# A change to a kernel

A Trainium2 kernel in raw Bass. Each change is traced through the code before it is run; then its result is given, and at the end why.

## The inputs

The reference program's inputs, by name, type and shape:

~~~text
L0_attn_x: float32 [2, 1024, 128]
L0_attn_ln_w: float32 [128]
L0_attn_ln_b: float32 [128]
L0_attn_qkv_w: float32 [384, 128]
L0_attn_qkv_b: float32 [384]
L0_attn_out_w: float32 [128, 128]
L0_attn_out_b: float32 [128]
L0_ffn_w_gate: float32 [352, 128]
L0_ffn_w_up: float32 [352, 128]
L0_ffn_w_down: float32 [128, 352]
L1_attn_gamma: float32 [1, 1, 128]
L1_attn_beta: float32 [1, 1, 128]
L1_attn_w_qkv: float32 [128, 384]
L1_attn_w_out: float32 [128, 128]
L1_attn_b_out: float32 [128]
L1_ffn_router_w: float32 [160, 128]
L1_ffn_expert_bias: float32 [160]
L1_ffn_w_gate: float32 [160, 64, 128]
L1_ffn_w_down: float32 [160, 128, 64]
L1_ffn_w_gate_shared: float32 [64, 128]
L1_ffn_w_down_shared: float32 [128, 64]
~~~

## The kernel

This version passes the check below. Parts that the changes do not touch are left out, as marked.

~~~python
import concourse.bass as bass
from concourse import mybir
from contextlib import ExitStack
F32 = mybir.dt.float32
F32R = mybir.dt.float32r
F16 = mybir.dt.float16
BF16 = mybir.dt.bfloat16
I32 = mybir.dt.int32
ALU = mybir.AluOpType
ACT = mybir.ActivationFunctionType
AX = mybir.AxisListType
P = 128
def two_block_layer_kernel(
    nc, x, ln_w, ln_b, qkv_w, qkv_b, out_w, out_b, w_gate, w_up, w_down,
    gamma, beta, w_qkv1, w_out1, b_out1, router_w, expert_bias, e_gate, e_down,
    sh_gate, sh_down, out,
):
    B, N, D = x.shape
    T = B * N
    NT = T // P
    NB = N // P
    GT = 4
    NG = NT // GT
    CH = 512
    NC = T // CH
    CB = N // CH
    H0, HD0 = 16, 8
    HG = 4
    NHG = H0 // HG
    NBH = B * NHG
    SCALE0 = float(HD0) ** 0.5
    I0 = w_gate.shape[0]
    FP, FA = 88, I0 // 88
    BLK = 16
    GRID_MAX = 6.0
    MAGIC = 1.5 * 2.0 ** 22
    TIE_DOWN = 1.0 - 2.0 ** -22
    H1, HD1 = 4, 32
    SCALE1 = float(HD1) ** -0.5
    NE, INTER, _ = e_gate.shape
    NP = NE // 2
    ROUTED_SCALE = 2.5
    HALF = T // 2
    NE2 = NE - P
    EPS = 1e-5
    assert D == P and T % CH == 0 and P < NE <= 2 * P and 2 * INTER == P and HD1 * H1 == P
    es = ExitStack()
    with es:
        def sb(name, shape, dt, stack=es):
            return stack.enter_context(nc.sbuf_tensor(name, shape, dt))
        def sem(name):
            return es.enter_context(nc.semaphore(name))
        PS = es.enter_context(nc.psum_tensor("PS", [P, 8, 512], F32))
        def bank(k):
            return PS[:, k, :]
        ident = sb("ident", [P, P], F32)
        ident16 = sb("ident16", [P, P], F16)
        identr = sb("identr", [P, P], F32R)
        X = sb("X", [P, NT, D], F32)
        XN = sb("XN", [P, NT, D], F32)
        Hn = sb("Hn", [P, NT, D], F32)
        HT = sb("HT", [P, T], F32)
# ... lines 63 to 84 left out
        shdT = sb("shdT", [P, P], F32)
        ph0 = ExitStack()
        qkvT = sb("qkvT", [P, 3 * D], F32, ph0)
        ss = sb("ss", [P, 2, GT * 32], F32, ph0)
        rt = sb("rt", [P, 2, GT * 32], F32, ph0)
        rn = sb("rn", [P, 2, GT * 32], F32, ph0)
        rw = sb("rw", [P, GT * 32], F32, ph0)
        V = sb("V", [P, NBH, NB, HG * HD0], F32, ph0)
        QT = sb("QT", [P, NHG, N], F16, ph0)
        KT = sb("KT", [P, NHG, N], F16, ph0)
        VS = sb("VS", [P, 2, NB, HG, 32], F32, ph0)
        rden = sb("rden", [P, 2, GT * HG], F32, ph0)
        guT = sb("guT", [P, 2, I0], F32, ph0)
        qy = sb("qy", [P, GT * I0], F32, ph0)
        qe = sb("qe", [P, GT * I0], F32, ph0)
        qs = sb("qs", [P, 128], F32, ph0)
        qi = sb("qi", [P, 128], F32, ph0)
        K4 = sb("K4", [P, 2, GT, H0, 4, HD0], F16, ph0)
        gu_raw = sb("gu_raw", [FP, 2 * FA, D], F32, ph0)
        dn_raw = sb("dn_raw", [P, I0], F32, ph0)
        Gs = sb("Gs", [P, 2, I0], F32, ph0)
        pre = ExitStack()
        qkvw_raw = sb("qkvw_raw", [P, 3, D], F32, pre)
        outw_raw = sb("outw_raw", [P, D], F32, pre)
        QK0 = sb("QK0", [P, 2, GT * 32, HD0], F32, pre)
        pre.close()
        NE_SLOTS = 8
        E = sb("E", [P, NE_SLOTS, 1024], F32, ph0)
        OS = sb("OS", [P, 2, CH], F32, ph0)
        outT = sb("outT", [P, D], F32, ph0)
        AO = sb("AO", [P, B, NB, NHG, HG * HD0], F32, ph0)
        dnT = sb("dnT", [FP, FA, P], F32, ph0)
        pre = ExitStack()
        QK1 = sb("QK1", [P, 2, GT * 32, HD0], F32, pre)
        HL = sb("HL", [P, 2, GT, 2, H0, 2, HD0], F16, pre)
        Q4 = sb("Q4", [P, 2, GT, H0, 4, HD0], F16, pre)
        pre.close()
        HF = sb("HF", [P, NT, I0], F32, ph0)
        hT = sb("hT", [FP, 2, FA, P], F32, ph0)
        aoT = sb("aoT", [P, 2, P], F32, ph0)
        ph0.close()
        QK = [QK0[:, 0], QK0[:, 1], QK1[:, 0], QK1[:, 1]]
        XQ, XQT = Hn, HT
        SQ = [a[:, 0:GT * 32 * HD0].rearrange("p (h d) -> p h d", d=HD0) for a in (qy, qe)]
        ph1 = ExitStack()
        XH = sb("XH", [P, T], F32R, ph1)
        XL = sb("XL", [P, T], F32R, ph1)
        EK = sb("EK", [P, B, N], F32, ph1)
# ... lines 133 to 146 left out
        CWT = sb("CWT", [P, 2, T], F32, ph1)
        CWB = sb("CWB", [P, 2, 2, HALF], F32, ph1)
        SHS = sb("SHS", [P, 2, CH], F32, ph1)
# ... lines 150 to 155 left out
        SI = sb("SI", [P, 2, CH], F32, ph1)
        HM = sb("HM", [P, 4, CH], F32, ph1)
        HH = sb("HH", [P, 4, CH], F32R, ph1)
        HLo = sb("HLo", [P, 4, CH], F32R, ph1)
        MT = sb("MT", [P, T], F32, ph1)
        ph1.close()
        names = (
            "ident_dve bh_act bl_dve ld_x0 ld_x1 ld_x2 ld_x3 ld_attn ld_ffn ld_l1 consts "
            "wT_pe wT_act var_dve sd_act r1_dve xn_pool h_dve hT_pe hT_act qkv_pe qkv_act ss_dve rt_act k4_dve "
            "qkT_pe qkT_act qkT_dve fw_dve fw_pe fw_act xq_dve xqT_pe xqT_dve gu_pe silu_act hf_dve hq_dve "
            "vs_pool qk_pe exp_act av_pe oc_dve oT_pe ao_dve shd_zero "
            "ffT_pe ffT_act ff_pe x1_dve "
            "w2T_pe w2T_act xT_pe xH_act xL_dve h1_pe h1_act rt_pe pr_act cp_dve ct_pe ct_act "
# ... lines 169 to 172 left out
        S = {n: sem(n) for n in names}
        ld_x = [S[f"ld_x{g}"] for g in range(NG)]
        cw_dram = nc.dram_tensor("combine_weights", [NE, T], F32).ap()
# ... lines 176 to 181 left out
        def load_gate(eng, j, q):
            eng.dma_start(wg_raw[:, q, :], one(eg_v, j, "o p h -> (o p) h")).then_inc(S[f"wgl{q}"], 16)
        def load_down(eng, j, q):
            eng.dma_start(wd_raw[:, q, :].rearrange("p (e i) -> p e i", e=2),
                          one(ed_v, j, "o h e i -> (o h) e i")).then_inc(S[f"wdl{q}"], 16)
        def logits(r):
            return bank(4 + r % 2)[:, 0:2 * NE].rearrange("p (t e) -> p t e", t=2)
        def load_combine(eng, j, q, half):
            c = slice(HALF * half, HALF * half + HALF)
            for e in range(2):
                row = cw_dram[bass.ds(j * 2 + e, 1), c]
                eng.dma_start(CWB[INTER * e:INTER * e + INTER, q, half, :], row.broadcast_to([INTER, HALF]))\
                   .then_inc(S[f"cwl{q}{half}"], 16)
        def one(a, j, form):
            return a[bass.ds(j, 1)].rearrange(form)
        AHEAD = 4
        STEPS = 2 * NC
        def by_act(t):
            return min(t, GT) + max(t - GT + 1, 0) // 2
        def by_dve(t):
            return t - by_act(t)
        def by_act_tiles(t0, t1):
            return [t for t in range(t0, t1) if t < GT or t % 2 == 0]
        GRP = NHG * CB
        STEPS0 = GRP * NB
        @block.sync
        def _(sp):
            for g in range(NG):
                sp.dma_start(X[:, GT * g:GT * g + GT, :], x_t[:, GT * g:GT * g + GT, :]).then_inc(ld_x[g], 16)
            sp.dma_start(qkvw_raw[:, :, :], qkv_w.rearrange("(a p) h -> p a h", p=P)).then_inc(S["ld_attn"], 16)
            sp.dma_start(outw_raw[:, :], out_w).then_inc(S["ld_attn"], 16)
            for n, a in enumerate((ln_w, ln_b)):
                sp.dma_start(cols[:, n:n + 1], col(a)).then_inc(S["ld_attn"], 16)
            sp.dma_start(qkvb[:, :], qkv_b.partition_broadcast(P)).then_inc(S["ld_attn"], 16)
            sp.dma_start(outb[:, :], out_b.partition_broadcast(P)).then_inc(S["ld_attn"], 16)
            for n, a in enumerate((w_gate, w_up)):
                sp.dma_start(gu_raw[:, FA * n:FA * n + FA, :], a.rearrange("(a p) h -> p a h", p=FP))\
                  .then_inc(S["ld_ffn"], 16)
            sp.dma_start(dn_raw[:, :], w_down).then_inc(S["ld_ffn"], 16)
            for n, a in enumerate((gamma, beta)):
                sp.dma_start(cols[:, 2 + n:3 + n], a.rearrange("a b d -> d (a b)")).then_inc(S["ld_l1"], 16)
            sp.dma_start(outb1[:, :], b_out1.partition_broadcast(P)).then_inc(S["ld_l1"], 16)
            sp.dma_start(ebias[:, :], expert_bias.partition_broadcast(P)).then_inc(S["ld_l1"], 16)
            sp.dma_start(w1[:, :], w_qkv1).then_inc(S["ld_l1"], 16)
            sp.dma_start(wo1[:, :], w_out1).then_inc(S["ld_l1"], 16)
            sp.dma_start(rt_raw[:, :, :], router_w.rearrange("(a p) h -> p a h", p=80)).then_inc(S["ld_l1"], 16)
            sp.dma_start(shg_raw[:, :], sh_gate).then_inc(S["ld_l1"], 16)
            sp.dma_start(shd_raw[:, :], sh_down).then_inc(S["ld_l1"], 16)
            sp.wait_ge(S["x1_dve"], NT)
            for q in range(2):
                load_gate(sp, q, q)
                load_down(sp, q, q)
            for half in range(2):
                c = slice(HALF * half, HALF * half + HALF)
                sp.wait_ge(S["ct_act"], NT // 4 * (half + 1))
                sp.dma_start(cw_dram[0:P, c], CWT[:, 0, c]).then_inc(S[f"cws{half}"], 16)
                sp.dma_start(cw_dram[P:NE, c], CWT[0:NE2, 1, c]).then_inc(S[f"cws{half}"], 16)
            for half in range(2):
                sp.wait_ge(S[f"cws{half}"], 32)
                for q in range(2):
                    load_combine(sp, q, q, half)
            with sp.Fori(0, NP // 2 - 1) as i:
                for q in range(2):
                    j = i * 2 + (2 + q)
                    sp.wait_ge(S["wg_pe"], i * 2 + (1 + q))
                    load_gate(sp, j, q)
                    sp.wait_ge(S["m_dve"], i * STEPS + (NC * q + NC // 2))
                    load_combine(sp, j, q, 0)
                    sp.wait_ge(S["wg_pe"], i * 2 + (2 + q))
                    load_down(sp, j, q)
                    sp.wait_ge(S["m_dve"], i * STEPS + (NC * q + NC))
                    load_combine(sp, j, q, 1)
            for g in range(NG):
                sp.wait_ge(S["fo_dve"], g + 1)
                sp.dma_start(out_t[:, GT * g:GT * g + GT, :], X[:, GT * g:GT * g + GT, :]).then_inc(S["stored"], 16)
            sp.wait_ge(S["stored"], 16 * NG)
        @block.gpsimd
        def _(pool):
            nc.gpsimd.memset(ident[:, :], 0.0)
            pool.drain()
            nc.gpsimd.affine_select(out=ident[:, :], in_=ident[:, :], compare_op=ALU.not_equal, fill=1.0,
                                    base=0, pattern=[[-1, P]], channel_multiplier=1).then_inc(S["consts"], 1)
            nc.gpsimd.memset(shdT[:, :], 0.0).then_inc(S["shd_zero"], 1)
            nc.gpsimd.memset(VS[:, :, :, :, :], 0.0)
            pool.drain()
            nc.gpsimd.memset(VS[:, :, :, :, HD0:HD0 + 1], 1.0)
            def stage_v(n, s):
                nc.gpsimd.tensor_copy(
                    VS[:, s, :, :, 0:HD0],
                    V[:, n, :, :].rearrange("p k (c d) -> p k c d", c=HG)).then_inc(S["vs_pool"], 1)
            pool.wait_ge(S["qkv_act"], NB)
            pool.drain()
            for s in range(2):
                stage_v(s, s)
            pool.drain()
            for g in range(NG):
                pool.wait_ge(S["r1_dve"], g // CB + 1)
                for t in range(GT * g, GT * g + GT):
                    last = nc.gpsimd.tensor_scalar(XN[:, t, :], X[:, t, :], mv[:, t, 0:1], ir[:, 0, t:t + 1],
                                                   ALU.subtract, ALU.mult)
                last.then_inc(S["xn_pool"], 1)
            pool.wait_ge(S["qkv_act"], NT)
            for n in range(2, NBH):
                pool.wait_ge(S["av_pe"], CB * NB * (n - 1))
                stage_v(n, n % 2)
            pool.wait_ge(S["x1_dve"], NT)
            nc.gpsimd.memset(hmask[:, :], 0.0)
            nc.gpsimd.memset(SHS[:, :, :], 0.0)
            pool.drain()
            for h in range(H1):
                r = slice(HD1 * h, HD1 * h + HD1)
                last = nc.gpsimd.memset(hmask[r, r], 1.0)
            last.then_inc(S["hmask_pool"], 1)
            pool.drain()
            pool.wait_ge(S["ld_l1"], 16 * 9)
            pool.wait_ge(S["h_dve"], 2 * NG)
            nc.gpsimd.tensor_tensor(X[:, :, :], X[:, :, :], XN[:, :, :], ALU.add)
            pool.drain()
            nc.gpsimd.tensor_tensor(X[:, :, :], X[:, :, :], outb1[:, :].unsqueeze(1).broadcast_to([P, NT, D]),
                                    ALU.add).then_inc(S["res_pool"], 1)
        @block.scalar
        def _(act):
            def copy(dst, src):
                return nc.scalar.activation(dst, src, ACT.Copy)
            def roots(n, tiles):
                act.wait_ge(S["var_dve"], n)
                gs = slice(tiles[0], tiles[-1] + 1)
                nc.scalar.activation(sd[:, :, gs], ve[:, :, gs], ACT.Sqrt).then_inc(S["sd_act"], 1)
            def h_T(g):
                act.wait_ge(S["hT_pe"], g + 1)
                nc.scalar.activation(HT[:, CH * g:CH * g + CH], bank(2 + g % 2), ACT.Identity,
                                     bias=cols[:, 1:2], scale=cols[:, 0:1]).then_inc(S["hT_act"], 1)
            def heads(g):
                for j in range(GT):
                    t = GT * g + j
                    act.wait_ge(S["qkv_pe"], t + 1)
                    src = bank(4 + t % 2)
                    qk = src[:, 0:2 * D].rearrange("p (h d) -> p h d", d=HD0)
                    copy(QK[g][:, 32 * j:32 * j + 32, :], qk)
                    nc.scalar.activation(SQ[g % 2][:, 32 * j:32 * j + 32, :], qk, ACT.Square)
                    copy(V[:, NHG * (t // NB):NHG * (t // NB) + NHG, t % NB, :], src[:, 2 * D:3 * D].rearrange("p (n w) -> p n w", n=NHG))\
                        .then_inc(S["qkv_act"], 1)
            roots(1, range(NB))
# ... lines 325 to 335 left out
            heads(1)
            h_T(3)
            def head_roots(g):
                act.wait_ge(S["ss_dve"], g + 1)
                nc.scalar.activation(rt[:, g % 2, :], ss[:, g % 2, :], ACT.Sqrt).then_inc(S["rt_act"], 1)
            def head_T(t):
                k = t % NB
                act.wait_ge(S["qkT_pe"], t + 1)
                src = bank(6 + t % 2).bitcast(F16).rearrange("p (w n t) -> p w n t", w=2, n=NHG)
                copy(KT[:, :, P * k:P * k + P], src[:, 1, :, :])
                copy(QT[:, :, P * k:P * k + P], src[:, 0, :, :]).then_inc(S["qkT_act"], 1)
            def exponentials(b):
                for st in range(STEPS0 * b, STEPS0 * b + STEPS0):
                    for u in range(2):
                        if st >= NE_SLOTS // 2:
                            act.wait_ge(S["av_pe"], st - NE_SLOTS // 2 + 1)
                        act.wait_ge(S["qk_pe"], 2 * st + u + 1)
                        nc.scalar.activation(E[:, (2 * st + u) % NE_SLOTS, :], PS[:, 2 * u:2 * u + 2, :], ACT.Exp,
                                             scale=SCALE0).then_inc(S["exp_act"], 1)
            head_roots(0)
            head_roots(1)
            heads(2)
            heads(3)
            act.wait_ge(S["w2T_pe"], 1)
            copy(rT[:, :], bank(0)[:, 0:NE])
            copy(shgT[:, :], bank(0)[:, NE:NE + INTER])
            act.wait_ge(S["shd_zero"], 1)
            copy(shdT[0:INTER, :], bank(0)[0:INTER, 256:256 + P]).then_inc(S["w2T_act"], 1)
            for t in by_act_tiles(0, NB):
                head_T(t)
            for g in (2, 3):
# ... lines 367 to 382 left out
            def x_T(g):
                act.wait_ge(S["xT_pe"], g + 1)
                copy(XH[:, CH * g:CH * g + CH], bank(2)).then_inc(S["xH_act"], 1)
                act.wait_ge(S["h1_pe"], g + 1)
                nc.scalar.activation(HT[:, CH * g:CH * g + CH], bank(3), ACT.Identity,
                                     bias=cols[:, 3:4], scale=cols[:, 2:3]).then_inc(S["h1_act"], 1)
            def probabilities(r):
                act.wait_ge(S["rt_pe"], r + 1)
                if r >= 2:
                    act.wait_ge(S["cp_dve"], r - 1)
                nc.scalar.activation(pr[:, r % 2, :, :], logits(r), ACT.Sigmoid).then_inc(S["pr_act"], 1)
# ... lines 394 to 398 left out
            for t in range(NT):
# ... lines 400 to 403 left out
                copy(aoT[:, t % 2, :], bank(6 + t % 2)[:, 0:P]).then_inc(S["ffT_act"], 1)
                if t % GT == 1 and t > GT:
                    roots(B + t // GT, range(t // GT * GT - GT, t // GT * GT))
                if t % GT == 0 and t >= 2 * GT:
# ... lines 408 to 410 left out
            def by_expert(r):
                act.wait_ge(S["ct_pe"], r + 1)
                c = slice(2 * P * r, 2 * P * r + 2 * P)
                copy(CWT[:, 0, c], bank(7)[:, 0:2 * P])
                copy(CWT[0:NE2, 1, c], bank(7)[0:NE2, 2 * P:4 * P]).then_inc(S["ct_act"], 1)
            def q1(c, k):
                act.wait_ge(S["q_pe"], c + 1)
                copy(Q1[:, CH * c:CH * c + CH], bank(k)).then_inc(S["q_act"], 1)
            def v1(g, k):
                act.wait_ge(S["v_pe"], g + 1)
                copy(V1[:, GT * g:GT * g + GT, :], bank(k).rearrange("p (t n) -> p t n", t=GT)).then_inc(S["v_act"], 1)
            def exp_k(b):
                act.wait_ge(S["km_dve"], b + 1)
                nc.scalar.activation(EK[:, b, :], PS[:, 0:CB, :], ACT.Exp,
                                     bias=kmax[:, b:b + 1], accum_out=ksum[:, b:b + 1]).then_inc(S["ek_act"], 1)
            def exp_T(g, k):
                act.wait_ge(S["ekT_pe"], g + 1)
                copy(EKt[:, GT * g:GT * g + GT, :], bank(k).rearrange("p (t n) -> p t n", t=GT))\
                    .then_inc(S["ekT_act"], 1)
            def shared(c):
                act.wait_ge(S["sh_pe"], max(2 * c, 1))
                nc.scalar.activation(SHS[0:INTER, c % 2, :], bank(4 + c % 2)[0:INTER, :], ACT.Silu).then_inc(S["sh_act"], 1)
# ... lines 433 to 466 left out
            def w_high(n, what, q, at_bank):
                act.wait_ge(S["wg_pe"], n)
                for dst, at in what:
                    last = copy(dst[:, q[at], :], bank(6 + at_bank)[:, P * at:P * at + P])
                last.then_inc(S["wgh_act"], 1)
            def silu(slot, count):
                act.wait_ge(S["g_pe"], count + 1)
                nc.scalar.activation(SI[:, slot % 2, :], bank(4 + slot % 2), ACT.Silu).then_inc(S["s_act"], 1)
            def high(slot, count):
                act.wait_ge(S["m_dve"], count + 1)
                copy(HH[:, slot % 4, :], HM[:, slot % 4, :]).then_inc(S["hi_act"], 1)
# ... lines 478 to 485 left out
            def expert_steps(i, last):
                for s in range(STEPS):
                    if not (last and s + AHEAD - 1 >= STEPS):
                        silu(s + AHEAD - 1, i * STEPS + (s + AHEAD - 1))
                    if not (last and s + AHEAD - 2 >= STEPS):
                        high(s + AHEAD - 2, i * STEPS + (s + AHEAD - 2))
                    q = s // NC
                    if s % NC == 0 and not (last and q == 1):
                        what = ((wdH, 1),) if last else ((wgH, 0), (wdH, 1))
                        w_high(i * 2 + (3 + q), what, (q, 1 - q), q)
# ... lines 496 to 498 left out
            for c in range(NC):
                act.wait_ge(S["d_pe"], NC * (NP - 1) + c + 1)
                copy(MT[:, CH * c:CH * c + CH], bank(c)).then_inc(S["mt_act"], 1)
        @block.vector
        def _(dve):
            TT, TS, STT = nc.vector.tensor_tensor, nc.vector.tensor_scalar, nc.vector.scalar_tensor_tensor
            def norm_stats(tiles):
                gs = slice(tiles[0], tiles[-1] + 1)
                for t in tiles:
                    if t % GT == 0:
                        dve.wait_ge(ld_x[t // GT], 16)
                    nc.vector.bn_stats(stats[:, t, :], X[:, t, :])
                dve.drain()
                for t in tiles:
                    nc.vector.bn_aggr(mv[:, t, :], stats[:, t, :])
                dve.drain()
                nc.vector.tensor_scalar_add(ve[:, 0, gs], mv[:, gs, 1], EPS)
                TS(ve[:, 1, gs], mv[:, gs, 1], 1.0 + EPS, EPS * EPS, ALU.mult, ALU.add).then_inc(S["var_dve"], 1)
            def inverse_root(dst, root, square, tmp):
                nc.vector.reciprocal(dst, root)
                dve.drain()
                TT(tmp, dst, dst, ALU.mult)
                dve.drain()
                TT(tmp, tmp, square, ALU.mult)
                dve.drain()
                TS(tmp, tmp, -0.5, 1.5, ALU.mult, ALU.add)
                dve.drain()
                TT(dst, dst, tmp, ALU.mult)
                dve.drain()
            def norm_roots(n, tiles):
                gs = slice(tiles[0], tiles[-1] + 1)
                dve.wait_ge(S["sd_act"], n)
                inverse_root(ir[:, :, gs], sd[:, :, gs], ve[:, :, gs], nt[:, :, gs])
            def norm(dst, n, t):
                return TS(dst[:, t, :], X[:, t, :], mv[:, t, 0:1], ir[:, n, t:t + 1], ALU.subtract, ALU.mult)
            def quantise(dst, src, parts, blocks):
                y = qy[0:parts, 0:blocks * BLK].rearrange("p (b k) -> p b k", k=BLK)
                e = qe[0:parts, 0:blocks * BLK].rearrange("p (b k) -> p b k", k=BLK)
# ... lines 537 to 556 left out
                dve.drain()
                return TT(dst, y, s.unsqueeze(2).broadcast_to(wide), ALU.mult)
            dve.wait_ge(S["consts"], 1)
            nc.vector.tensor_copy(ident16[:, :], ident[:, :])
            nc.vector.tensor_copy(identr[:, :], ident[:, :]).then_inc(S["ident_dve"], 1)
            for b in range(B):
                norm_stats(range(NB * b, NB * b + NB))
# ... lines 564 to 573 left out
            def square_sums(g):
                dve.wait_ge(S["qkv_act"], GT * (g + 1))
                nc.vector.tensor_reduce(ss[:, g % 2, :], SQ[g % 2], AX.X, ALU.add)
                dve.drain()
                nc.vector.tensor_scalar_max(ss[:, g % 2, :], ss[:, g % 2, :], 1e-24).then_inc(S["ss_dve"], 1)
            def split_heads(g):
                dve.wait_ge(S["rt_act"], g + 1)
                qk = QK[g][:, :, :]
                inverse_root(rn[:, g % 2, :], rt[:, g % 2, :], ss[:, g % 2, :], rw[:, :])
                TT(qk, qk, rn[:, g % 2, :].unsqueeze(2).broadcast_to([P, GT * 32, HD0]), ALU.mult)
                dve.drain()
                hl = HL[:, g % 2, :, :, :, :, :].rearrange("p t w h s d -> p (t w h) s d")
                nc.vector.tensor_copy(hl[:, :, 0, :], qk)
                dve.drain()
                TT(hl[:, :, 1, :], qk, hl[:, :, 0, :], ALU.subtract)
                dve.drain()
            def head_rows(g):
                for j in range(GT):
                    src = HL[:, g % 2, j, 0, :, :, :].rearrange("p h s d -> p h (s d)")
                    nc.vector.tensor_copy(Q4[:, g % 2, j, :, :, :].rearrange("p h (u s) d -> p h u (s d)", u=2),
                                          src.unsqueeze(2).broadcast_to([P, H0, 2, 2 * HD0]))
                    for part in range(2):
                        src = HL[:, g % 2, j, 1, :, part, :].unsqueeze(2).broadcast_to([P, H0, 2, HD0])
                        last = nc.vector.tensor_copy(K4[:, g % 2, j, :, 2 * part:2 * part + 2, :], src)
                last.then_inc(S["k4_dve"], 1)
            def head_T(t):
                k = t % NB
                dve.wait_ge(S["qkT_pe"], t + 1)
                src = bank(6 + t % 2).bitcast(F16).rearrange("p (w n t) -> p w n t", w=2, n=NHG)
                nc.vector.tensor_copy(KT[:, :, P * k:P * k + P], src[:, 1, :, :])
                nc.vector.tensor_copy(QT[:, :, P * k:P * k + P], src[:, 0, :, :]).then_inc(S["qkT_dve"], 1)
            def divide(m):
                b, n, c = m // GRP, m // CB % NHG, m % CB
                dve.wait_ge(S["oT_pe"], m + 1)
                src = bank(6 + m % 2).rearrange("p (t c w) -> p (t c) w", t=GT, c=HG)
                nc.vector.reciprocal(rden[:, m % 2, :], src[:, :, HD0])
                dve.drain()
                dst = AO[:, b, GT * c:GT * c + GT, n, :].rearrange("p t (c d) -> p t c d", c=HG)
                src = src.rearrange("p (t c) w -> p t c w", c=HG)
                rd = rden[:, m % 2, :].rearrange("p (t c) -> p t c", c=HG)
                TT(dst, src[:, :, :, 0:HD0], rd.unsqueeze(3).broadcast_to([P, GT, HG, HD0]),
                   ALU.mult).then_inc(S["ao_dve"], 1)
            def output(m):
                dve.wait_ge(S["av_pe"], NB * (m + 1))
                if m >= 2:
                    dve.wait_ge(S["oT_pe"], m - 1)
                nc.vector.tensor_copy(OS[:, m % 2, :], bank(4 + m % 2)).then_inc(S["oc_dve"], 1)
                if m % GRP >= 1:
                    divide(m - 1)
                if m % GRP == GRP - 1:
                    divide(m)
            def quantise_weights():
                dve.wait_ge(S["ld_ffn"], 48)
                gu = gu_raw[:, :, :].rearrange("p a (b k) -> p (a b) k", k=BLK)
                quantise(gu, gu, FP, 2 * FA * D // BLK).then_inc(S["fw_dve"], 1)
                dve.drain()
                dn = dn_raw[:, :].rearrange("p (b k) -> p b k", k=BLK)
                quantise(dn, dn, P, I0 // BLK).then_inc(S["fw_dve"], 1)
                dve.drain()
            def quantise_x(g):
                dve.wait_ge(S["hT_pe"], NG)
                dve.wait_ge(S["xn_pool"], g + 1)
                v = [a[:, GT * g:GT * g + GT, :].rearrange("p t (b k) -> p (t b) k", k=BLK) for a in (XQ, XN)]
                quantise(v[0], v[1], P, GT * D // BLK).then_inc(S["xq_dve"], 1)
                dve.drain()
            def quantise_hidden(g):
                dve.drain()
                v = HF[:, GT * g:GT * g + GT, :].rearrange("p t (b k) -> p (t b) k", k=BLK)
                quantise(v, v, P, GT * I0 // BLK).then_inc(S["hq_dve"], 1)
            def residual():
                dve.drain()
                TT(X[:, :, :], X[:, :, :], XN[:, :, :], ALU.add)
                dve.drain()
                TT(X[:, :, :], X[:, :, :], outb[:, :].unsqueeze(1).broadcast_to([P, NT, D]), ALU.add)
            def second_heads(g):
                split_heads(g)
                head_rows(g)
# ... lines 651 to 666 left out
            for g in range(NG):
                quantise_x(g)
                output(3 + g)
            for m in range(3 + NG, GRP):
                output(m)
            def x_T(g):
                dve.wait_ge(S["xqT_pe"], g + 1)
                nc.vector.tensor_copy(XQT[:, CH * g:CH * g + CH], bank(3 + g % 3)).then_inc(S["xqT_dve"], 1)
            for g in range(NG):
                x_T(g)
# ... lines 677 to 691 left out
            def x1(t):
                dve.wait_ge(S["ff_pe"], t + 1)
                TT(X[:, t, :], X[:, t, :], bank(t % 2)[:, 0:D], ALU.add).then_inc(S["x1_dve"], 1)
            def norms(tiles):
                for t in tiles:
                    norm(XN, 0, t)
                    last = norm(Hn, 1, t)
                if t % GT == GT - 1:
                    last.then_inc(S["h_dve"], 1)
            def x_low(g):
                dve.wait_ge(S["xH_act"], g + 1)
                c = slice(CH * g, CH * g + CH)
                TT(XL[:, c], bank(2), XH[:, c].bitcast(F32), ALU.subtract).then_inc(S["xL_dve"], 1)
# ... lines 705 to 741 left out
            def k_max(b):
                dve.wait_ge(S["k_pe"], CB * (b + 1))
                nc.vector.tensor_reduce(kmax[:, b:b + 1], PS[:, 0:CB, :], AX.XY, ALU.max, negate=True)\
                    .then_inc(S["km_dve"], 1)
            def context(b):
                dve.wait_ge(S["cx_pe"], b + 1)
                TT(ctxs[:, b, :], bank(2 + b)[:, 0:P], hmask[:, :], ALU.mult).then_inc(S["cx_dve"], 1)
            def mixed(b):
                dve.wait_ge(S["mix_pe"], b + 1)
                TS(mix[:, b, :], bank((6, 2)[b])[:, 0:P], krec[:, b:b + 1], None, ALU.mult).then_inc(S["mix_dve"], 1)
# ... lines 752 to 771 left out
            def w_low(n, what, q, at_bank):
                dve.wait_ge(S["wgh_act"], n)
                for dst, hi, at in what:
                    last = TT(dst[:, q[at], :], bank(6 + at_bank)[:, P * at:P * at + P], hi[:, q[at], :].bitcast(F32),
                              ALU.subtract)
                last.then_inc(S["wgl_dve"], 1)
            def weigh(slot, count, loaded):
                q, half, c = slot // NC % 2, slot // 2 % 2, slot % 2
                dve.wait_ge(S["s_act"], count + 1)
                if c == 0:
                    dve.wait_ge(S[f"cwl{q}{half}"], loaded)
                TT(HM[:, slot % 4, :], SI[:, slot % 2, :], CWB[:, q, half, CH * c:CH * c + CH], ALU.mult)\
                    .then_inc(S["m_dve"], 1)
            def low(slot, count):
                dve.wait_ge(S["hi_act"], count + 1)
                TT(HLo[:, slot % 4, :], HM[:, slot % 4, :], HH[:, slot % 4, :].bitcast(F32), ALU.subtract)\
                    .then_inc(S["lo_dve"], 1)
# ... lines 789 to 794 left out
            def expert_steps(i, last):
                for s in range(STEPS):
                    if not (last and s + AHEAD - 1 >= STEPS):
                        n = s + AHEAD - 1
                        weigh(n, i * STEPS + n, i * 32 + 32 * (1 + n // STEPS))
                    if not (last and s + AHEAD - 2 >= STEPS):
                        low(s + AHEAD - 2, i * STEPS + (s + AHEAD - 2))
                    q = s // NC
                    if s % NC == 0 and not (last and q == 1):
                        what = ((wdL, wdH, 1),) if last else ((wgL, wgH, 0), (wdL, wdH, 1))
                        w_low(i * 2 + (3 + q), what, (q, 1 - q), q)
            with dve.Fori(0, NP // 2 - 1) as i:
                expert_steps(i, False)
            expert_steps(NP // 2 - 1, True)
            dve.wait_ge(S["res_pool"], 1)
            for g in range(NG):
# ... lines 811 to 814 left out
        def _(pe):
            MM, TR = nc.tensor.matmul, nc.tensor.transpose
            pe.wait_ge(S["consts"], 1)
            pe.wait_ge(S["ld_attn"], 96)
            for a in range(3):
                last = TR(bank(0)[:, P * a:P * a + P], qkvw_raw[:, a, :], ident[:, :])
            last.then_inc(S["wT_pe"], 1)
            TR(bank(1)[:, 0:P], outw_raw[:, :], ident[:, :]).then_inc(S["wT_pe"], 1)
            def h_T(g):
                pe.wait_ge(S["h_dve"], g + 1)
                if g >= 2:
                    pe.wait_ge(S["hT_act"], g - 1)
                for j in range(GT):
                    last = TR(bank(2 + g % 2)[:, P * j:P * j + P], Hn[:, GT * g + j, :], ident[:, :])
                last.then_inc(S["hT_pe"], 1)
            def qkv(g):
                pe.wait_ge(S["hT_act"], g + 1)
                for j in range(GT):
                    t = GT * g + j
                    if t >= 2:
                        pe.wait_ge(S["qkv_act"], t - 1)
                    o = bank(4 + t % 2)[:, 0:3 * D]
                    MM(o, HT[:, P * t:P * t + P], qkvT[:, :], start=True, stop=False)
                    for part in range(2):
                        last = MM(o, identr[:, :], qkvbr[:, part, :], start=False, stop=(part == 1))
                    last.then_inc(S["qkv_pe"], 1)
            def heads_T(t):
                g, j = t // GT, t % GT
                pe.wait_ge(S["k4_dve"], g + 1)
                if t >= 2 and t - 2 in by_act_tiles(0, NT):
                    pe.wait_ge(S["qkT_act"], by_act(t - 1))
                elif t >= 2:
                    pe.wait_ge(S["qkT_dve"], by_dve(t - 1))
                dst = bank(6 + t % 2).bitcast(F16)
                for n in range(NHG):
                    hs = slice(HG * n, HG * n + HG)
                    q = Q4[:, g % 2, j, hs, :, :].rearrange("p c s d -> p (c s d)")
                    k = K4[:, g % 2, j, hs, :, :].rearrange("p c s d -> p (c s d)")
                    TR(dst[:, P * n:P * n + P], q, ident16[:, :])
                    last = TR(dst[:, P * (NHG + n):P * (NHG + n + 1)], k, ident16[:, :])
                last.then_inc(S["qkT_pe"], 1)
            def scores(st, u):
                n, c, k = st // (CB * NB) % NHG, st // NB % CB, st % NB
                if st >= 1:
                    pe.wait_ge(S["exp_act"], 2 * st + u - 1)
                for h in range(2 * u, 2 * u + 2):
                    r = slice(32 * h, 32 * h + 32)
                    last = MM(bank(h), KT[r, n, P * k:P * k + P], QT[r, n, CH * c:CH * c + CH],
                              start=True, stop=True)
                last.then_inc(S["qk_pe"], 1)
            def values(st):
                m, k = st // NB, st % NB
                s = m // CB % 2
                pe.wait_ge(S["exp_act"], 2 * st + 2)
                if st % (CB * NB) == 0:
                    pe.wait_ge(S["vs_pool"], m // CB + 1)
                if k == 0 and m >= 2:
                    pe.wait_ge(S["oc_dve"], m - 1)
                for c in range(HG):
                    e = E[:, (2 * st + c // 2) % NE_SLOTS, CH * (c % 2):CH * (c % 2) + CH]
                    last = MM(PS[32 * c:32 * c + 32, 4 + m % 2, :], VS[:, s, k, c, :], e,
                              start=(k == 0), stop=(k == NB - 1), skip_group_check=True)
                last.then_inc(S["av_pe"], 1)
            def out_T(m):
                pe.wait_ge(S["oc_dve"], m + 1)
                if m >= 2:
                    pe.wait_ge(S["ao_dve"], m - 1)
                for j in range(GT):
                    last = TR(bank(6 + m % 2)[:, P * j:P * j + P], OS[:, m % 2, P * j:P * j + P], ident[:, :])
                last.then_inc(S["oT_pe"], 1)
            LAG = 2
            def attention(b):
                st0, st1 = STEPS0 * b, STEPS0 * b + STEPS0
                for st in range(st0, st1):
                    scores(st, 0)
                    if st >= st0 + LAG:
                        values(st - LAG)
                    scores(st, 1)
                    if st % NB == LAG + 2 and st > st0 + NB:
                        out_T(st // NB - 1)
                for st in range(st1 - LAG, st1):
                    values(st)
                out_T(st1 // NB - 1)
            h_T(0)
            h_T(1)
            pe.wait_ge(S["wT_act"], 2)
            pe.wait_ge(S["ident_dve"], 1)
            pe.wait_ge(S["bl_dve"], 1)
            qkv(0)
            h_T(2)
            qkv(1)
            h_T(3)
            qkv(2)
            qkv(3)
            pe.wait_ge(S["ld_l1"], 16 * 9)
            for a in range(2):
                TR(bank(0)[:, 80 * a:80 * a + 80], rt_raw[:, a, :], ident[0:80, 0:80])
            TR(bank(0)[:, NE:NE + INTER], shg_raw[:, :], ident[0:INTER, 0:INTER])
            TR(bank(0)[0:INTER, 256:256 + P], shd_raw[:, :], ident[:, :]).then_inc(S["w2T_pe"], 1)
            for t in range(NB):
                heads_T(t)
            pe.wait_ge(S["w2T_act"], 1)
            pe.wait_ge(S["qkT_act"], by_act(NB))
            pe.wait_ge(S["qkT_dve"], by_dve(NB))
            pe.wait_ge(S["qkv_act"], NT)
            attention(0)
            pe.wait_ge(S["exp_act"], 2 * STEPS0)
            pe.wait_ge(S["ao_dve"], GRP)
            pe.wait_ge(S["fw_dve"], 1)
            for w in range(2):
                for a in range(FA):
                    last = TR(bank(w)[:, FP * a:FP * a + FP], gu_raw[:, FA * w + a, :], ident[0:FP, 0:FP])
            last.then_inc(S["fw_pe"], 1)
            pe.wait_ge(S["fw_dve"], 2)
            pe.wait_ge(S["hT_act"], NG)
            for a in range(FA):
                last = TR(bank(2)[0:FP, P * a:P * a + P], dn_raw[:, FP * a:FP * a + FP], ident[:, :])
            last.then_inc(S["fw_pe"], 1)
            for g in range(NG):
# ... lines 934 to 936 left out
                for j in range(GT):
                    last = TR(bank(3 + g % 3)[:, P * j:P * j + P], XQ[:, GT * g + j, :], ident[:, :])
                last.then_inc(S["xqT_pe"], 1)
            pe.wait_ge(S["fw_act"], 2)
            for t in range(NT):
                if t <= 1:
                    pe.wait_ge(S["xqT_dve"], 1 if t == 0 else NG)
                if t >= 3:
                    pe.wait_ge(S["hf_dve"], t - 2)
                for w in range(2):
                    last = MM(bank(2 * (t % 3) + w)[:, 0:I0], XQT[:, P * t:P * t + P], guT[:, w, :],
                              start=True, stop=True)
                last.then_inc(S["gu_pe"], 1)
                if t < NB:
# ... lines 951 to 955 left out
            pe.wait_ge(S["hq_dve"], NG)
            pe.wait_ge(S["ao_dve"], 2 * GRP)
            def ff_T(t):
                if t >= 2:
                    pe.wait_ge(S["ffT_act"], t - 1)
                for a in range(FA):
                    TR(bank(4 + t % 2)[0:FP, P * a:P * a + P], HF[:, t, FP * a:FP * a + FP], ident[:, :])
                b, k = t // NB, t % NB
                TR(bank(6 + t % 2)[:, 0:P], AO[:, b, k, :, :].rearrange("p n w -> p (n w)"), ident[:, :])\
                    .then_inc(S["ffT_pe"], 1)
            def ff_mm(t):
                pe.wait_ge(S["ffT_act"], t + 1)
                if t >= 2:
                    pe.wait_ge(S["x1_dve"], t - 1)
                for a in range(FA):
                    MM(bank(t % 2)[:, 0:D], hT[:, t % 2, a, :], dnT[:, a, :], start=(a == 0), stop=False)
                MM(bank(t % 2)[:, 0:D], aoT[:, t % 2, :], outT[:, :], start=False, stop=True)\
                    .then_inc(S["ff_pe"], 1)
# ... lines 974 to 1010 left out
            def combine_T(r):
                pe.wait_ge(S["cp_dve"], r + 1)
                if r >= 1:
                    pe.wait_ge(S["ct_act"], r)
                for t in range(2):
                    w = cw[:, r % 2, t, :]
                    TR(bank(7)[:, P * t:P * t + P], w[:, 0:P], ident[:, :])
                    last = TR(bank(7)[0:NE2, P * (2 + t):P * (3 + t)], w[:, P:NE], ident[:, :])
                last.then_inc(S["ct_pe"], 1)
            def k_T(b):
                for c in range(CB):
                    n = CB * b + c
                    MM(bank(c), w1[:, D:2 * D], HT[:, CH * n:CH * n + CH], start=True, stop=True)\
                        .then_inc(S["k_pe"], 1)
            def q_T(c, k):
                MM(bank(k), w1[:, 0:D], HT[:, CH * c:CH * c + CH], start=True, stop=True).then_inc(S["q_pe"], 1)
            def v_tiles(g, k):
                for j in range(GT):
                    t = GT * g + j
                    last = MM(bank(k)[:, P * j:P * j + P], HT[:, P * t:P * t + P], w1[:, 2 * D:3 * D],
                              start=True, stop=True)
                last.then_inc(S["v_pe"], 1)
            def exp_T(g, k):
                for j in range(GT):
                    n = GT * (g % CB) + j
                    last = TR(bank(k)[:, P * j:P * j + P], EK[:, g // CB, P * n:P * n + P], ident[:, :])
                last.then_inc(S["ekT_pe"], 1)
            def context(b):
                for k in range(NB):
                    t = NB * b + k
                    last = MM(bank(2 + b)[:, 0:P], V1[:, t, :], EKt[:, t, :], start=(k == 0), stop=(k == NB - 1))
                last.then_inc(S["cx_pe"], 1)
            def mix_w(b):
                pe.wait_ge(S["cx_dve"], b + 1)
                MM(bank((6, 2)[b])[:, 0:P], ctxs[:, b, :], wo1[:, :], start=True, stop=True).then_inc(S["mix_pe"], 1)
            def shared_gate(c):
                if c >= 2:
                    pe.wait_ge(S["sh_act"], c - 1)
                o, c = bank(4 + c % 2)[0:INTER, :], slice(CH * c, CH * c + CH)
                MM(o, shgTr[:, 0, :], XH[:, c], start=True, stop=False)
                MM(o, shgTr[:, 0, :], XL[:, c], start=False, stop=False)
                MM(o, shgTr[:, 1, :], XH[:, c], start=False, stop=True).then_inc(S["sh_pe"], 1)
            pe.wait_ge(S["bl_dve"], 2)
            route(0)
# ... lines 1055 to 1102 left out
            for c in range(NC):
                pe.wait_ge(S["mix_dve"], c // CB + 1)
                MM(bank(c), mix[:, c // CB, :], Q1[:, CH * c:CH * c + CH], start=True, stop=False,
                   skip_group_check=True)
            combine_T(6)
            combine_T(7)
            def weights_T(gate_q, down_q, loads, at_bank):
                gate_n, down_n = loads
                last = None
                o = bank(6 + at_bank)
                if gate_q is not None:
                    pe.wait_ge(S[f"wgl{gate_q}"], gate_n)
                    last = TR(o[:, 0:P], wg_raw[:, gate_q, :], ident[:, :])
                if down_q is not None:
                    pe.wait_ge(S[f"wdl{down_q}"], down_n)
                    last = TR(o[:, P:2 * P], wd_raw[:, down_q, :], ident[:, :])
                last.then_inc(S["wg_pe"], 1)
            weights_T(0, 0, (16, 16), 0)
            for c in range(NC):
                pe.wait_ge(S["sh_act"], c + 1)
                MM(bank(c), shdT[:, :], SHS[:, c % 2, :], start=False, stop=False,
                   skip_group_check=True).then_inc(S["sh_pe"], 1)
                if c + 2 < NC:
                    shared_gate(c + 2)
            def gate(slot, count, q):
                if count is not None:
                    pe.wait_ge(S["s_act"], count)
                c = slice(CH * (slot % NC), CH * (slot % NC) + CH)
                o = bank(4 + slot % 2)
                MM(o, wgH[:, q, :], XH[:, c], start=True, stop=False)
                MM(o, wgH[:, q, :], XL[:, c], start=False, stop=False)
                MM(o, wgL[:, q, :], XH[:, c], start=False, stop=True).then_inc(S["g_pe"], 1)
            def down(slot, count, q, stop):
                pe.wait_ge(S["lo_dve"], count + 1)
                o, s = bank(slot % NC), slot % 4
                MM(o, wdH[:, q, :], HH[:, s, :], start=False, stop=False, skip_group_check=True)
                MM(o, wdH[:, q, :], HLo[:, s, :], start=False, stop=False, skip_group_check=True)
                MM(o, wdL[:, q, :], HH[:, s, :], start=False, stop=stop, skip_group_check=True)\
                    .then_inc(S["d_pe"], 1)
# ... lines 1142 to 1147 left out
            def expert_steps(i, last):
                for s in range(STEPS):
                    q, c = s // NC, s % NC
                    if c == 0:
                        pe.wait_ge(S["wgl_dve"], i * 2 + (2 + q))
                    down(s, i * STEPS + s, q, last and q == 1)
                    if c == 0 and not (last and q == 1):
                        weights_T(None if last else q, 1 - q, (i * 16 + 32, i * 16 + 16 * (1 + q)), q)
                    if not (last and s + AHEAD >= STEPS):
                        gate(s + AHEAD, i * STEPS + (s + AHEAD - 1), (s + AHEAD) // NC % 2)
# ... lines 1158 to 1166 left out
_INS = ['L0_attn_x', 'L0_attn_ln_w', 'L0_attn_ln_b', 'L0_attn_qkv_w', 'L0_attn_qkv_b', 'L0_attn_out_w',
# ... lines 1168 to 1170 left out
_OUTS = [((2, 1024, 128), 'float32')]
def kernel(**inputs):
# ... lines 1173 to 1178 left out
    for name in _INS:
        a = _np.ascontiguousarray(inputs[name])
        arrays[f"in_{name}_dram"] = a
        args.append(nc.dram_tensor(f"in_{name}_dram", a.shape, _mybir.dt.from_np(a.dtype), kind="ExternalInput").ap())
    for i, (shape, dtype) in enumerate(_OUTS):
        dt = _mybir.dt.from_np(_np.dtype(dtype))
        args.append(nc.dram_tensor(f"out_{i}_dram", shape, dt, kind="ExternalOutput").ap())
# ... lines 1186 to 1190 left out
~~~

## The check

Each version is built for the chip and then run in the instruction-level simulator with its race detector on. The run must end, and the outputs must be finite and agree with the reference within bounds. A version can fail by a data race, a semaphore race, a deadlock, NaN or inf, wrong values, a read of memory that it has not written, or a refusal by the build. The simulator fills memory that was never written with NaN and refuses most reads of bytes that still belong to an earlier tile.

## Change 1, to the kernel above

~~~diff
--- before.py
+++ after.py
@@ -24,6 +24,7 @@
     CH = 512
     NC = T // CH
     CB = N // CH
+    RING = 6
     H0, HD0 = 16, 8
     HG = 4
     NHG = H0 // HG
@@ -108,8 +109,7 @@
         outw_raw = sb("outw_raw", [P, D], F32, pre)
         QK0 = sb("QK0", [P, 2, GT * 32, HD0], F32, pre)
         pre.close()
-        NE_SLOTS = 8
-        E = sb("E", [P, NE_SLOTS, 1024], F32, ph0)
+        E = sb("E", [P, RING, 3, CH], F32, ph0)
         OS = sb("OS", [P, 2, CH], F32, ph0)
         outT = sb("outT", [P, D], F32, ph0)
         AO = sb("AO", [P, B, NB, NHG, HG * HD0], F32, ph0)
@@ -204,6 +204,8 @@
             return [t for t in range(t0, t1) if t < GT or t % 2 == 0]
         GRP = NHG * CB
         STEPS0 = GRP * NB
+        UNITS = STEPS0 * HG
+        TRIOS = -(-UNITS // 3)
         @block.sync
         def _(sp):
             for g in range(NG):
@@ -345,13 +347,13 @@
                 copy(KT[:, :, P * k:P * k + P], src[:, 1, :, :])
                 copy(QT[:, :, P * k:P * k + P], src[:, 0, :, :]).then_inc(S["qkT_act"], 1)
             def exponentials(b):
-                for st in range(STEPS0 * b, STEPS0 * b + STEPS0):
-                    for u in range(2):
-                        if st >= NE_SLOTS // 2:
-                            act.wait_ge(S["av_pe"], st - NE_SLOTS // 2 + 1)
-                        act.wait_ge(S["qk_pe"], 2 * st + u + 1)
-                        nc.scalar.activation(E[:, (2 * st + u) % NE_SLOTS, :], PS[:, 2 * u:2 * u + 2, :], ACT.Exp,
-                                             scale=SCALE0).then_inc(S["exp_act"], 1)
+                for g in range(TRIOS):
+                    n, w = TRIOS * b + g, min(3, UNITS - 3 * g)
+                    if g >= RING:
+                        act.wait_ge(S["av_pe"], STEPS0 * b + (3 * (g - RING) + 2) // HG + 1)
+                    act.wait_ge(S["qk_pe"], n + 1)
+                    nc.scalar.activation(E[:, n % RING, 0:w, :], PS[:, 3 * (n % 2):3 * (n % 2) + w, :], ACT.Exp,
+                                         scale=SCALE0).then_inc(S["exp_act"], 1)
             head_roots(0)
             head_roots(1)
             heads(2)
@@ -605,7 +607,7 @@
             def divide(m):
                 b, n, c = m // GRP, m // CB % NHG, m % CB
                 dve.wait_ge(S["oT_pe"], m + 1)
-                src = bank(6 + m % 2).rearrange("p (t c w) -> p (t c) w", t=GT, c=HG)
+                src = bank(7).rearrange("p (t c w) -> p (t c) w", t=GT, c=HG)
                 nc.vector.reciprocal(rden[:, m % 2, :], src[:, :, HD0])
                 dve.drain()
                 dst = AO[:, b, GT * c:GT * c + GT, n, :].rearrange("p t (c d) -> p t c d", c=HG)
@@ -617,7 +619,7 @@
                 dve.wait_ge(S["av_pe"], NB * (m + 1))
                 if m >= 2:
                     dve.wait_ge(S["oT_pe"], m - 1)
-                nc.vector.tensor_copy(OS[:, m % 2, :], bank(4 + m % 2)).then_inc(S["oc_dve"], 1)
+                nc.vector.tensor_copy(OS[:, m % 2, :], bank(6)).then_inc(S["oc_dve"], 1)
                 if m % GRP >= 1:
                     divide(m - 1)
                 if m % GRP == GRP - 1:
@@ -853,48 +855,52 @@
                     TR(dst[:, P * n:P * n + P], q, ident16[:, :])
                     last = TR(dst[:, P * (NHG + n):P * (NHG + n + 1)], k, ident16[:, :])
                 last.then_inc(S["qkT_pe"], 1)
-            def scores(st, u):
-                n, c, k = st // (CB * NB) % NHG, st // NB % CB, st % NB
-                if st >= 1:
-                    pe.wait_ge(S["exp_act"], 2 * st + u - 1)
-                for h in range(2 * u, 2 * u + 2):
+            def scores(b, g):
+                n = TRIOS * b + g
+                if n >= 2:
+                    pe.wait_ge(S["exp_act"], n - 1)
+                for u in range(3 * g, min(3 * g + 3, UNITS)):
+                    st, h = u // HG, u % HG
+                    p, c, k = st // (CB * NB), st // NB % CB, st % NB
                     r = slice(32 * h, 32 * h + 32)
-                    last = MM(bank(h), KT[r, n, P * k:P * k + P], QT[r, n, CH * c:CH * c + CH],
+                    last = MM(bank(3 * (n % 2) + u % 3), KT[r, p, P * k:P * k + P], QT[r, p, CH * c:CH * c + CH],
                               start=True, stop=True)
                 last.then_inc(S["qk_pe"], 1)
-            def values(st):
-                m, k = st // NB, st % NB
+            def values(b, st):
+                m, k = GRP * b + st // NB, st % NB
                 s = m // CB % 2
-                pe.wait_ge(S["exp_act"], 2 * st + 2)
                 if st % (CB * NB) == 0:
                     pe.wait_ge(S["vs_pool"], m // CB + 1)
-                if k == 0 and m >= 2:
-                    pe.wait_ge(S["oc_dve"], m - 1)
+                if k == 0 and m >= 1:
+                    pe.wait_ge(S["oc_dve"], m)
                 for c in range(HG):
-                    e = E[:, (2 * st + c // 2) % NE_SLOTS, CH * (c % 2):CH * (c % 2) + CH]
-                    last = MM(PS[32 * c:32 * c + 32, 4 + m % 2, :], VS[:, s, k, c, :], e,
+                    u = HG * st + c
+                    e = E[:, (TRIOS * b + u // 3) % RING, u % 3, :]
+                    last = MM(PS[32 * c:32 * c + 32, 6, :], VS[:, s, k, c, :], e,
                               start=(k == 0), stop=(k == NB - 1), skip_group_check=True)
                 last.then_inc(S["av_pe"], 1)
             def out_T(m):
                 pe.wait_ge(S["oc_dve"], m + 1)
-                if m >= 2:
-                    pe.wait_ge(S["ao_dve"], m - 1)
+                if m >= 1:
+                    pe.wait_ge(S["ao_dve"], m)
                 for j in range(GT):
-                    last = TR(bank(6 + m % 2)[:, P * j:P * j + P], OS[:, m % 2, P * j:P * j + P], ident[:, :])
+                    last = TR(bank(7)[:, P * j:P * j + P], OS[:, m % 2, P * j:P * j + P], ident[:, :])
                 last.then_inc(S["oT_pe"], 1)
-            LAG = 2
+            def after(st):
+                return (HG * st + HG - 1) // 3 + (3 if st % NB == 0 and st else 2)
             def attention(b):
-                st0, st1 = STEPS0 * b, STEPS0 * b + STEPS0
-                for st in range(st0, st1):
-                    scores(st, 0)
-                    if st >= st0 + LAG:
-                        values(st - LAG)
-                    scores(st, 1)
-                    if st % NB == LAG + 2 and st > st0 + NB:
-                        out_T(st // NB - 1)
-                for st in range(st1 - LAG, st1):
-                    values(st)
-                out_T(st1 // NB - 1)
+                done = 0
+                for g in range(TRIOS):
+                    scores(b, g)
+                    while after(done) <= g:
+                        values(b, done)
+                        done += 1
+                        if done % NB == 3 and done > NB:
+                            out_T(GRP * b + done // NB - 1)
+                pe.wait_ge(S["exp_act"], TRIOS * (b + 1))
+                for st in range(done, STEPS0):
+                    values(b, st)
+                out_T(GRP * b + GRP - 1)
             h_T(0)
             h_T(1)
             pe.wait_ge(S["wT_act"], 2)
@@ -918,7 +924,6 @@
             pe.wait_ge(S["qkT_dve"], by_dve(NB))
             pe.wait_ge(S["qkv_act"], NT)
             attention(0)
-            pe.wait_ge(S["exp_act"], 2 * STEPS0)
             pe.wait_ge(S["ao_dve"], GRP)
             pe.wait_ge(S["fw_dve"], 1)
             for w in range(2):
~~~

### Trace

1. Hunks in order.
- `RING = 6` is added.
- `E` goes from `[P, 8, 1024]` to `[P, RING, 3, CH]` F32, that is 32768 to 36864 bytes per partition.
- `UNITS = STEPS0 * HG`, `TRIOS = -(-UNITS // 3)`.
- `exponentials` runs per trio: reads banks 3*(n%2).., writes E slot n%6, waits `av_pe` and `qk_pe`, increments `exp_act`.
- `divide` reads bank 7. `output` reads bank 6.
- `scores`, `values`, `out_T` and `attention` are rewritten: scores in banks 0-5, values in bank 6, transposes in bank 7. `after` is new, and `values` loses its `exp_act` wait.
- `pe.wait_ge(S["exp_act"], 2 * STEPS0)` after `attention(0)` is removed.

2. Numbers: B=2, N=1024, NB=8, CB=2, NHG=4, GRP=8, STEPS0=64, UNITS=256, TRIOS=86. Trio 85 holds only unit 255, so w = min(3, 256-255) = 1.

3. Do writer and readers agree on banks and slots? PE writes unit u into `bank(3 * (n % 2) + u % 3)`, and ACT reads `3*(n%2)` for w banks.
- Unit 0: bank 0, E slot 0 index 0. Unit 5: n=1, bank 5, slot 1 index 2.
- Unit 255, b=0: n=85, bank 3, slot 1 index 0; ACT reads bank 3 alone.
- b=1, g=0: n=86, banks 0-2, slot 2; `values` uses (86+0)%6 = 2.
All agree. The short trio leaves two thirds of its slot stale, but no unit 256 is read.

4. Is a score bank overwritten while ACT reads it? `scores` waits `exp_act >= n-1`, meaning exponentials 0..n-2 are finished. Trio 2 waits for 1, trio 43 for 42, trio 85 for 84, and n=86 for 85. The bank triple was last used by n-2. Closed. Row tiles within a trio use three different h and three different banks, and reuse of a bank comes only after that wait, so two row tiles never share a bank concurrently.

5. `values` has no wait of its own for E. Is its last trio ready? It needs trio (4st+3)//3 and runs only when `after(st) <= g`, with after at least that trio + 2. The preceding `scores(b, g)` waited for trio g-2.
- st=0: trio 1, after=3; scores(3) waited for `exp_act >= 2`, so trios 0 and 1 are done.
- st=8: trio 11, after=14, covered through 12.
- st=62: trio 83, after=85; scores(85) waited for 84, covering 0..83.
- st=63: after=87, so it is left to the tail, where `exp_act >= TRIOS * (b + 1)` = 86 covers everything.
For b=1 the wait at g is 86+g-1, which covers the same local trios. Closed.

6. Is an E slot overwritten too early? ACT at g>=6 waits `64*b + (3*(g-6)+2)//4 + 1`. At g=6 it is 1: trio 0 has units 0-2, all in st 0. At g=7 it is 2: units 3-5 end in st 1. At g=85 it is 60: unit 239 is in st 59. For b=1, g<6 has no `av_pe` wait, yet the slots belonged to trios 80-85 of batch 0. There `qk_pe >= n+1` comes from a score matmul issued after all values of batch 0, and the Trainium skill (TensorE page) states that matmuls start and complete in program order. Closed by the `qk_pe` wait.

7. Can PE and ACT block each other? scores(g) needs exp(g-2), which needs values s = (3(g-8)+2)//4. Since 4s+3 <= 3g-19, after(s) is at most g-7+3 = g-4, so it was issued before scores(g). At g=8: s=0, after 3. There is slack of several trios, so no cycle.

8. Bank 6 is now single. values(k=0, m) waits `oc_dve >= m`, so output(m-1) has copied it out; m=1 waits for 1, m=15 for 15. output(m) waits `av_pe >= 8(m+1)`. DVE needs `oT_pe >= m-1`: out_T(m-2) is issued at done = 8(m-1)+3, earlier than output(m) can start. No cycle.

9. Bank 7: out_T(m) waits `oc_dve >= m+1` and `ao_dve >= m`. divide(m-1) runs inside output(m) and waits `oT_pe >= m`. out_T(0) is at done=11, out_T(1) at 19 and out_T(6) at 59. At the end of the batch output(7) copies, divide(6) needs out_T(6), then out_T(7) has oc 8 and ao 7, then divide(7). For m=8, `ao_dve >= 8` already holds. The chain progresses. `quantise_x` between outputs waits only `hT_pe` 4 and `xn_pool`, both produced apart from attention. The DVE lines before the first outputs are partly left out.

10. Hand-over into attention(0): banks 4,5 held qkv, closed by `qkv_act >= NT`; banks 6,7 held head transposes, closed by `qkT_act` and `qkT_dve`; bank 0 by `w2T_act`; banks 2,3 by hT_act waits inside qkv. Afterwards fw and xq transposes write banks 0-5; the moved `exp_act` wait of 86 closes them, and `ao_dve >= GRP` closes 6 and 7. The removed count 128 would no longer be reached (the total is 86), and it is indeed gone.

11. Hand-over into attention(1): the lines around the call are left out. Gate tile 15 used banks 0,1 and tile 14 used 4,5. The earlier score matmul already wrote bank 0, so it needed tile 15 consumed; consumption goes in tile order through `hf_dve`, which would include tile 14. Bank 6 was read by the head copies that also fill KT/QT, needed by the scores. This stays an inference. Later, ff writes to banks 0, 1, 4-7 follow `exp_act` 172 and `ao_dve` 16.

12. V staging: `av_pe` still counts one per step, 128 in total, so `CB * NB * (n - 1)` and `vs_pool >= m // CB + 1` keep their meaning.

13. SBUF aliasing: E covers qkvw_raw, outw_raw and QK0 (10240 bytes). QK0's last read on DVE precedes `k4_dve`, then heads_T, scores and `qk_pe`, so exp follows. OS, outT, AO, dnT, HF, hT and aoT move up by 4096 relative to ph1. The printed ph1 writes that may precede the end of ff are XH and XL at offsets 0-16384, far below E; SHS and the weight loads wait `x1_dve >= NT`. The full space total cannot be formed; growth is 4 KiB.

14. Legality: one ACTIVATE reads [128,3,512] fp32 from PSUM, 1536 elements, under the 4K limit in the Trainium skill's ScalarE page. Each matmul still writes 512 columns of one bank.

15. Weighing: no fault is found in the printed lines. The riskiest new access is the read of E in `values` without its own wait, closed by `exp_act >= n-1` in `scores` together with `after`, and by the tail wait of 86 per batch. What remains is the left-out entry to attention(1) and any unseen count on `exp_act`. A pass is expected.

Verdict before the run: it passes the check (chance of passing: 89 in 100).

### Result

The version passed the check. It also gave the right result on a Trainium2 chip.

## Why change 1 passed

A near version failed with a data race:

~~~text
PsumBankConflict: PSUM bank conflict (core 0): Activation READ(PS) and the earlier PE WRITE(PS) both use PSUM bank 0, partitions 0-31, and nothing orders them: the earlier instruction is PE instruction #141 and engine Activation is only synchronized with PE instructions through #140.
Prior Instruction I-2736 :  PE Matmult out=[dt.float32@PS_set+256:[[4096, 128], [1, 256]]] in=[dt.float16@QT_set+256:[[4096, 32], [1, 256]], dt.float16@KT_set:[[4096, 32], [1, 128]]] start_tensor_calc=True stop_tensor_calc=True tile_size=(32, 128) tile_position=(0, 0) 
[cut]
~~~

From that version to this one (the hunks that bear on the fault; 6 others are left out):

~~~diff
--- before.py
+++ after.py
@@ -347,11 +348,11 @@
                 copy(QT[:, :, P * k:P * k + P], src[:, 0, :, :]).then_inc(S["qkT_act"], 1)
             def exponentials(b):
-                for st in range(STEPS0 * b, STEPS0 * b + STEPS0):
-                    for u in range(2):
-                        if st >= NE_SLOTS // 2:
-                            act.wait_ge(S["av_pe"], st - NE_SLOTS // 2 + 1)
-                        act.wait_ge(S["qk_pe"], 2 * st + u + 1)
-                        nc.scalar.activation(E[:, (2 * st + u) % NE_SLOTS, :], PS[:, 0:HG, HQ * u:HQ * u + HQ], ACT.Exp,
-                                             scale=SCALE0).then_inc(S["exp_act"], 1)
+                for g in range(TRIOS):
+                    n, w = TRIOS * b + g, min(3, UNITS - 3 * g)
+                    if g >= RING:
+                        act.wait_ge(S["av_pe"], STEPS0 * b + (3 * (g - RING) + 2) // HG + 1)
+                    act.wait_ge(S["qk_pe"], n + 1)
+                    nc.scalar.activation(E[:, n % RING, 0:w, :], PS[:, 3 * (n % 2):3 * (n % 2) + w, :], ACT.Exp,
+                                         scale=SCALE0).then_inc(S["exp_act"], 1)
             head_roots(0)
             head_roots(1)
@@ -855,48 +856,50 @@
                     last = TR(dst[:, P * (NHG + n):P * (NHG + n + 1)], k, ident16[:, :])
                 last.then_inc(S["qkT_pe"], 1)
-            def scores(st, u):
-                n, c, k = st // (CB * NB) % NHG, st // NB % CB, st % NB
-                if st >= 1:
-                    pe.wait_ge(S["exp_act"], 2 * st + u - 1)
-                q0 = CH * c + HQ * u
-                for h in range(HG):
+            def scores(b, g):
+                n = TRIOS * b + g
+                if n >= 2:
+                    pe.wait_ge(S["exp_act"], n - 1)
+                for u in range(3 * g, min(3 * g + 3, UNITS)):
+                    st, h = u // HG, u % HG
+                    p, c, k = st // (CB * NB), st // NB % CB, st % NB
                     r = slice(32 * h, 32 * h + 32)
-                    last = MM(bank(h)[:, HQ * u:HQ * u + HQ], KT[r, n, P * k:P * k + P], QT[r, n, q0:q0 + HQ],
-                              start=True, stop=True, skip_group_check=True)
+                    last = MM(bank(3 * (n % 2) + u % 3), KT[r, p, P * k:P * k + P], QT[r, p, CH * c:CH * c + CH],
+                              start=True, stop=True)
                 last.then_inc(S["qk_pe"], 1)
-            def values(st):
-                m, k = st // NB, st % NB
+            def values(b, st):
+                m, k = GRP * b + st // NB, st % NB
                 s = m // CB % 2
-                pe.wait_ge(S["exp_act"], 2 * st + 2)
                 if st % (CB * NB) == 0:
                     pe.wait_ge(S["vs_pool"], m // CB + 1)
-                if k == 0 and m >= 2:
-                    pe.wait_ge(S["oc_dve"], m - 1)
+                if k == 0 and m >= 1:
+                    pe.wait_ge(S["oc_dve"], m)
                 for c in range(HG):
-                    sl = 2 * st % NE_SLOTS
-                    e = E[:, sl:sl + 2, HQ * c:HQ * c + HQ]
-                    last = MM(PS[32 * c:32 * c + 32, 4 + m % 2, :], VS[:, s, k, c, :], e,
+                    u = HG * st + c
+                    e = E[:, (TRIOS * b + u // 3) % RING, u % 3, :]
+                    last = MM(PS[32 * c:32 * c + 32, 6, :], VS[:, s, k, c, :], e,
                               start=(k == 0), stop=(k == NB - 1), skip_group_check=True)
                 last.then_inc(S["av_pe"], 1)
             def out_T(m):
                 pe.wait_ge(S["oc_dve"], m + 1)
-                if m >= 2:
-                    pe.wait_ge(S["ao_dve"], m - 1)
+                if m >= 1:
+                    pe.wait_ge(S["ao_dve"], m)
                 for j in range(GT):
-                    last = TR(bank(6 + m % 2)[:, P * j:P * j + P], OS[:, m % 2, P * j:P * j + P], ident[:, :])
+                    last = TR(bank(7)[:, P * j:P * j + P], OS[:, m % 2, P * j:P * j + P], ident[:, :])
                 last.then_inc(S["oT_pe"], 1)
-            LAG = 2
+            def after(st):
+                return (HG * st + HG - 1) // 3 + (3 if st % NB == 0 and st else 2)
             def attention(b):
-                st0, st1 = STEPS0 * b, STEPS0 * b + STEPS0
-                for st in range(st0, st1):
-                    scores(st, 0)
-                    if st >= st0 + LAG:
-                        values(st - LAG)
-                    scores(st, 1)
-                    if st % NB == LAG + 2 and st > st0 + NB:
-                        out_T(st // NB - 1)
-                for st in range(st1 - LAG, st1):
-                    values(st)
-                out_T(st1 // NB - 1)
+                done = 0
+                for g in range(TRIOS):
+                    scores(b, g)
+                    while after(done) <= g:
+                        values(b, done)
+                        done += 1
+                        if done % NB == 3 and done > NB:
+                            out_T(GRP * b + done // NB - 1)
+                pe.wait_ge(S["exp_act"], TRIOS * (b + 1))
+                for st in range(done, STEPS0):
+                    values(b, st)
+                out_T(GRP * b + GRP - 1)
             h_T(0)
             h_T(1)
~~~

The place most open to failure is the sharing of PSUM banks between PE and Activation.

Trio n is written to `bank(3 * (n % 2) + u % 3)` and read from `PS[:, 3 * (n % 2):...]`. While Activation reads one trio, PE writes the other three banks. PE returns to the same banks with trio n+2 only after `pe.wait_ge(S["exp_act"], n - 1)`, which then asks for n+1 finished exponentials, trio n included. Activation starts trio n only at `qk_pe >= n + 1`.

The near version wrote both query halves into the same four banks, `bank(h)[:, HQ * u:HQ * u + HQ]`, and read `PS[:, 0:HG, HQ * u:HQ * u + HQ]`. Its message names a PE write at `PS_set+256`, from `QT_set+256` and the start of KT. That is h = 0 of `scores(0, 1)`. At st = 0 that call has no `exp_act` wait. The read is likely the u = 0 exponential, released by `qk_pe >= 1`. The columns are disjoint, but bank 0 and partitions 0-31 are shared.

The rule comes from the message and from the Trainium skill's PSUM page: order accesses by bank and quadrant, not by address. The original kernel was protected by separate bank pairs, `PS[:, 2 * u:2 * u + 2, :]`. The near version on a chip: not run.

The trace in hindsight. The forecast was right. Step 4 decided it, with step 3's bank count: exponential n and the write of trio n+1 use different banks, and reuse waits for `exp_act`. Steps 5 to 9 recount correctly, 86 trios and `after` values of 3, 14, 85 and 87 included.

Step 10 is false in "the total is 86": that is batch 0's count, and both batches give 172. Its conclusion stands, since batch 1's exponentials need scores queued behind that wait, so 128 would never be met.

Step 11 rested on left-out lines and called itself an inference. Step 9 noted left-out DVE lines, and step 13 could not form the full space total. The pass settles these for the simulator and the build, and the chip run gave the right result.

To carry over. When a change regroups PSUM buffers between PE and Activation, list the banks and quadrants that each engine can touch at once, and check that the wait before a bank's reuse covers its last read. Disjoint columns of one bank do not separate two engines.
